# A change to a kernel

A Trainium2 kernel in raw Bass for eight cores. Each change is traced through the code before it is run; then its result is given, and at the end why.

## The kernel

This version passes the check below. Parts that the changes do not touch are left out, as marked.

~~~python
import numpy as np
from contextlib import ExitStack
import concourse.bass as bass
import concourse.mybir as mybir
from concourse.bass_utils import run_bass_kernel_spmd
F32 = mybir.dt.float32
BF16 = mybir.dt.bfloat16
I32 = mybir.dt.int32
AF = mybir.ActivationFunctionType
ALU = mybir.AluOpType
AX = mybir.AxisListType
D = 1024
DC = 8
TT = 512
TC = 4
HM = 4096
HF = 2048
# ... lines 18 to 41 stand in the diff
    dx = nc.dram_tensor("x", [S, D], F32, kind="ExternalInput")
    dy = nc.dram_tensor("y", [S, D], F32, kind="ExternalOutput")
# ... lines 44 to 57 left out
    d_id = nc.dram_tensor("ident_f32", [128, 128], F32, kind="ExternalInput")
    d_bconst = nc.dram_tensor("bconst", [128, 512], BF16, kind="ExternalInput")
    d_slot0 = nc.dram_tensor("slot0", [NSL, 2], I32, kind="ExternalInput")
# ... lines 61 to 67 stand in the diff
    ec1 = [nc.dram_tensor(f"ec1{h}", [NE * 128, 8192], BF16, kind="Internal") for h in "ab"]
    ec2 = [nc.dram_tensor(f"ec2{h}", [NE * 128, 8192], BF16, kind="Internal") for h in "ab"]
    sc1 = nc.dram_tensor("sc1", [128, 8 * HF], BF16, kind="Internal")
    sc2 = nc.dram_tensor("sc2", [128, 16 * D], BF16, kind="Internal")
    yd = nc.dram_tensor("yd", [NT, 128, 4096], BF16, kind="Internal")
    x1d = nc.dram_tensor("x1d", [S, D], F32, kind="Internal")
# ... lines 74 to 78 left out
    sb = lambda n, s, d=F32: ctx.enter_context(nc.sbuf_tensor(n, s, d))
    ident = sb("ident", [128, 128])
    bconst = sb("bconst_s", [128, 512], BF16)
    identb, tri, ones128 = bconst[:, 0:128], bconst[:, 128:256], bconst[:, 256:384]
    ones_b = bconst[0:1, 256:384]
    iotas = sb("iotas_s", [128, 64])
    IO_E, IO_E4, IO_P, IO_J = 0, 8, 16, 20
    rowsb = sb("rowsb", [1, 2048 + 16], BF16)
    rb2all = sb("rb2all", [NE + 1, 1024], BF16)
    w2kT = sb("w2kT", [NE + 1, S], BF16)
    routw = sb("routw", [128, 64], BF16)
    colsb = sb("colsb", [128, 128])
    CB_STATE, CB_GATE, CB_MLP1, CB_SB1 = 0, 8, 24, 56
# ... lines 92 to 95 left out
    hcol = sb("hcol", [128, 16])
    stx = sb("stx", [128, 48])
# ... lines 98 to 103 stand in the diff
    r01 = sb("r01", [128, 8])
    rr = sb("rr", [128, 4])
# ... lines 106 to 113 left out
    tmp = sb("tmp", [128, 32])
    w2k = sb("w2k", [128, 32])
    mb = sb("mb", [128, 32], BF16)
    runb = sb("runb", [128, 8])
# ... lines 118 to 134 left out
    at = lambda n, off, s, d=F32: nc.alloc_sbuf_tensor_at(n, s, d, offset=A0 + off * K)
    GW = at("GW", 0, [128, 16384], BF16)
    STW = at("STW", 32, [128, 8192], BF16)
    X0 = [at("X0a", 48, [128, 4096]), at("X0b", 64, [128, 4096])]
    Ftn = at("Ftn", 80, [128, 4096])
# ... lines 140 to 144 left out
    DR = [at(f"DR{i}", 144 + 2 * i, [128, 512]) for i in range(2)]
    Bys = [at(f"Bys{i}", 152 + 8 * i, [128, 4096], BF16) for i in range(2)]
# ... lines 147 to 160 stand in the diff
           [at("EW1ba", 48, [128, 8192], BF16), at("EW1bb", 64, [128, 8192], BF16)]]
    EW2 = [[at("EW2aa", 32, [128, 8192], BF16), at("EW2ab", 112, [128, 8192], BF16)],
# ... lines 163 to 165 left out
    RB = [at(f"RB{i}", 148 + i, [128, 16]) for i in range(2)]
    HE = [at(f"HE{i}", 152 + 8 * i, [128, 16 * GT], BF16) for i in range(2)]
# ... lines 168 to 170 left out
    HS = [at("HS0", 32, [128, 8192], BF16), at("HS1", 112, [128, 8192], BF16)]
    AC = [at(f"AC{i}", 80 + 4 * i, [128, D]) for i in range(4)]
# ... lines 173 to 186 stand in the diff
        c_pt0 c_pt1 c_pt2 c_xg0 c_xg1 c_w10a c_w10b c_w11a c_w11b c_w20a c_w20b c_w21a c_w21b
        c_f1a c_f1b c_f2a c_f2b
# ... lines 189 to 191 left out
    sm = {n: ctx.enter_context(nc.semaphore(n)) for n in names}
# ... lines 193 to 197 left out
    rows_t = lambda d, t: d.ap()[t * TT:(t + 1) * TT, :].rearrange("(tc p) f -> p tc f", p=128)
    fold = lambda buf: buf[:, :].rearrange("p (tc f) -> p tc f", f=D)
    chunk = lambda d, c: d.ap()[c * 128:(c + 1) * 128, :]
    on = lambda ap: bass.IndirectOffsetOnAxis(ap=ap, axis=0)
# ... lines 202 to 213 stand in the diff
    convs = [(ec[h].ap()[e * 128:(e + 1) * 128, :].rearrange("p (c n) -> p c n", n=1024),
              kcn(dw["rw1"].ap()[e], 0, h * 1024, 1024) if ec is ec1 else kcn(dw["rw2"].ap()[e], h * 1024, 0, 1024))
             for e in range(NE) for ec in (ec1, ec2) for h in range(2)]
# ... lines 217 to 221 left out
    def sync_program(q):
        q.dma_start(ident[:, :], d_id.ap()).then_inc(sm["c_id"], 16)
        q.dma_start(fold(X0[0]), rows_t(dx, 0)).then_inc(c_x[0], 16)
# ... lines 225 to 231 left out
        q.dma_start(Bys[0][:, 0:2 * D].bitcast(F32), dw["state_b"].ap()).then_inc(sm["c_sb"], 16)
        q.dma_start(sld.ap(), d_slot0.ap()).then_inc(sm["c_sl0"], 16)
        for t in range(NT):
            if t + 2 < NT:
                q.wait_ge(sm["v_tn"], t + 1)
                q.dma_start(fold(X0[t % 2]), rows_t(dx, t + 2)).then_inc(c_x[t % 2], 16)
            else:
                q.wait_ge(sm["v_tn"], t + 1)
                q.dma_start(fold(M[t % 2]), rows_t(dx, t % 2)).then_inc(sm[f"c_m{t % 2}"], 16)
            if t >= 1:
                q.wait_ge(sm["v_scan"], 8 * t)
# ... lines 243 to 303 stand in the diff
                q.wait_ge(sm["p_sh"], 16 * (t - 1))
            q.dma_start(XL[t % 2][:, :], xtd.ap()[t]).then_inc(sm[f"c_xl{t % 2}"], 16)
# ... lines 306 to 343 left out
    def gpsimd_program(g):
        def cast(i):
            dst, source = convs[i]
            g.dma_start(dst, source).then_inc(sm[f"c_cv{i // 4}"], 16)
# ... lines 348 to 365 left out
        for t in range(NT - 1):
            g.wait_ge(sm["p_state"], 16 * t + 1)
            if t < 2:
                for i in range(9 * t, 9 * t + 9):
                    src, k0, n0 = man[i]
                    g.dma_start(wcache.ap()[i].rearrange("p (c n) -> p c n", n=512),
                                kcn(dw[src].ap(), k0, n0, 512)).then_inc(sm["c_rc"], 16)
# ... lines 373 to 377 left out
        def scatter_ids(t):
            g.wait_ge(sm["v_idx"], t + 1)
            for n in range(TC * t, TC * t + TC):
                for i in range(2):
# ... lines 382 to 395 stand in the diff
        bound = g.to_reg(NE * 128 - 1)
        g.wait_ge(sm["c_sca"], 16 * 8 * NT)
# ... lines 398 to 417 left out
        def load_first(j, h):
# ... lines 419 to 425 stand in the diff
        def load_second(j, h):
            if j < 2:
                g.wait_ge(sm["v_tn4"], NT)
                g.wait_ge(sm["c_x1"], 16 * NT)
# ... lines 430 to 475 left out
    def tensor_program(pe):
        def piece(kind, t, i):
            g = RIDX[(kind, t, i)]
            pe.wait_ge(sm[f"c_r{g % NR}"], 16 * (g // NR + 1))
            return RS[g % NR]
# ... lines 481 to 515 left out
        def state(t, fo):
# ... lines 517 to 521 left out
            for which in range(2):
# ... lines 523 to 528 left out
                for kc in range(DC):
                    c0 = kc * 1024 + fo * 128
                    ins = pe.matmul(BK(4 + (2 * fo + which) % 4), STW[:, c0:c0 + 128],
# ... lines 532 to 605 stand in the diff
            pe.wait_ge(sm["v_fin"], 4 * (t + 1))
            for tc in range(TC):
                for kc in range(DC):
                    pe.matmul(BK(3)[:, tc * 8:tc * 8 + 8], xT[:, kc * 512 + tc * 128: kc * 512 + (tc + 1) * 128],
                              routw[:, kc * 8:(kc + 1) * 8], start=(kc == 0), stop=False)
                ins = pe.matmul(BK(3)[:, tc * 8:tc * 8 + 8], ones_b, rowsb[0:1, 2048:2048 + 8],
# ... lines 612 to 632 stand in the diff
        for fc in range(DC):
            tr1(0, fc)
        for t in range(NT):
# ... lines 636 to 642 left out
            for fo in range(8):
# ... lines 644 to 646 left out
                    tr1(t + 1, 5 + 2 * fo)
# ... lines 648 to 675 stand in the diff
        weights_t(NT - 1)
        tensor_experts(pe)
        tensor_shared(pe)
    def tensor_experts(pe):
        def transposed(j):
# ... lines 681 to 684 left out
            for q in range(2):
                if j >= 1:
                    pe.wait_ge(sm["a_he"], 16 * (j - 1) + 13 + q)
                for kk in range(4):
                    for h in range(2):
                        ins = pe.transpose(BKB(q)[:, kk * GT + h * 128:kk * GT + (h + 1) * 128],
# ... lines 691 to 734 left out
    def tensor_shared(pe):
# ... lines 736 to 749 left out
        for t in range(NT):
# ... lines 751 to 753 left out
            for tc in range(TC):
                for fh in range(2):
                    n = 8 * t + 2 * tc + fh
                    bk = 4 + n % 4
# ... lines 758 to 762 left out
                    pe.matmul(BK(bk), w2kT[:, t * TT + tc * 128:t * TT + (tc + 1) * 128],
                              rb2all[:, fh * 512:(fh + 1) * 512], start=False, stop=True).then_inc(sm["p_sw2"], 1)
    def scalar_program(s):
        def xnf(t, fc):
            s.wait_ge(sm["p_tr1"], 8 * t + fc + 1)
            s.activation(XNF[:, fc * 512:(fc + 1) * 512], BK(fc % 4), AF.Identity,
                         scale=colsb[:, CB_N1W + fc:CB_N1W + fc + 1],
                         bias=colsb[:, CB_N1B + fc:CB_N1B + fc + 1]).then_inc(sm["a_xnf"], 1)
# ... lines 771 to 785 stand in the diff
            xnf(0, fc)
        for t in range(NT):
            for fo in range(8):
                s.wait_ge(sm["p_gate"], 16 * t + fo + 1)
                s.activation(BK(fo % 4), BK(fo % 4), AF.Silu,
                             bias=colsb[:, CB_GATE + fo:CB_GATE + fo + 1]).then_inc(sm["a_silu"], 1)
            for fo in range(8):
                s.wait_ge(sm["p_gate"], 16 * t + 8 + fo + 1)
                s.activation(Bgg[:, fo * 512:(fo + 1) * 512], BK(fo % 4), AF.Silu,
                             bias=colsb[:, CB_GATE + 8 + fo:CB_GATE + 8 + fo + 1]).then_inc(sm["a_gg"], 1)
# ... lines 796 to 798 left out
            else:
                s.wait_ge(sm["v_scan"], 8 * t)
            s.activation(dtmp[:, :], BK(7), AF.Exp, bias=bbar[:, 0:1])
            s.drain()
            s.activation(drep[:, :], dtmp[:, :], AF.Ln, bias=1.0).then_inc(sm["a_ds"], 1)
            s.drain()
            s.activation(darep[:, :], drep[:, :], AF.Exp, scale=-1.0).then_inc(sm["a_da"], 1)
            if t + 1 < NT:
                s.wait_ge(sm["v_xg"], 8 * (t + 1))
# ... lines 808 to 828 stand in the diff
            if j >= 2:
                s.wait_ge(sm["p_e2"], 4 * (j - 1))
            for hc in range(16):
                s.wait_ge(sm["p_e1"], 16 * j + hc + 1)
                s.activation(HE[par][:, hc * GT:(hc + 1) * GT], BK(hc % 4)[:, 0:GT], AF.Gelu,
                             bias=RB[par][:, hc:hc + 1]).then_inc(sm["a_he"], 1)
        for t in range(NT):
            for hc in range(16):
                s.wait_ge(sm["p_sh"], 16 * t + hc + 1)
# ... lines 838 to 843 left out
    def vector_program(v):
        def newton(dst, var, n):
            v.tensor_scalar(nv[:, 0:n], var, EPS, None, ALU.add)
            v.drain()
            v.tensor_scalar(ni[:, 0:n], nv[:, 0:n].bitcast(I32), 1, None, ALU.logical_shift_right)
            v.drain()
            v.tensor_scalar(dst.bitcast(I32), ni[:, 0:n], -1.0, 1597463007.0, ALU.mult, ALU.add)
            v.drain()
            for _ in range(3):
                v.scalar_tensor_tensor(nt_[:, 0:n], dst, -0.5, dst, ALU.mult, ALU.mult)
                v.drain()
                v.tensor_tensor(nt_[:, 0:n], nt_[:, 0:n], nv[:, 0:n], ALU.mult)
                v.drain()
                v.scalar_tensor_tensor(dst, nt_[:, 0:n], 1.5, dst, ALU.add, ALU.mult)
                v.drain()
        def stats(src, st, mv):
            for tc in range(TC):
                for h in range(2):
                    v.bn_stats(st[:, tc * 12 + 6 * h: tc * 12 + 6 * h + 6],
                               src[:, tc * 1024 + 512 * h: tc * 1024 + 512 * (h + 1)])
            v.drain()
            aggregate(st, mv)
        def aggregate(st, mv):
            for tc in range(TC):
                v.bn_aggr(mv[:, tc * 2:tc * 2 + 2], st[:, tc * 12:tc * 12 + 12])
            v.drain()
        def normed(dst, src, mean, scale):
            for tc in range(TC):
                ins = v.tensor_scalar(dst[:, tc * 1024:(tc + 1) * 1024], src[:, tc * 1024:(tc + 1) * 1024],
                                      mean[tc], scale[tc], ALU.subtract, ALU.mult)
            return ins
        cols4 = lambda buf, c0, step=1: [buf[:, c0 + step * tc:c0 + step * tc + 1] for tc in range(TC)]
# ... lines 876 to 900 left out
        def normed0(t):
            if t >= 1:
                v.wait_ge(sm["p_tr1"], 8 * t)
            normed(Ftn, X0[t % 2], cols4(mean0, TC * t), cols4(r01, 4 * (t % 2))).then_inc(sm["v_tn"], 1)
        def to_bf16(t, fc):
# ... lines 906 to 966 stand in the diff
        v.memset(rb2all[:, :], 0.0)
# ... lines 968 to 972 left out
        for fc in range(DC):
            to_bf16(0, fc)
        for t in range(NT):
# ... lines 976 to 997 left out
            if t + 2 < NT:
# ... lines 999 to 1004 stand in the diff
                    if t >= 2:
# ... lines 1006 to 1011 stand in the diff
                                       ALU.add, ALU.mult).then_inc(sm["v_u"], 1)
                v.wait_ge(sm["p_state"], 16 * t + 2 * fo + 2)
                v.drain()
                v.scalar_tensor_tensor(DR[fo % 2][:, :], BK(4 + (2 * fo + 1) % 4), bias, UR[fo % 2][:, :],
                                       ALU.add, ALU.mult).then_inc(sm["v_dbu"], 1)
# ... lines 1017 to 1022 left out
                v.tensor_tensor_scan(Bys[par][:, fo * 512:(fo + 1) * 512], darep[:, :], DR[fo % 2][:, :], init,
                                     ALU.mult, ALU.add).then_inc(sm["v_scan"], 1)
            v.drain()
# ... lines 1026 to 1048 stand in the diff
        vector_tables(v)
        vector_experts(v)
        vector_shared(v, newton)
    def vector_routing(v):
        g3 = lambda buf: buf[:, 0:32].rearrange("p (c e) -> p c e", e=NE)
        per_c = lambda buf, c0: buf[:, c0:c0 + TC].unsqueeze(2).to_broadcast([128, TC, NE])
        per_e = lambda buf, c0: buf[:, c0:c0 + NE].unsqueeze(1).to_broadcast([128, TC, NE])
# ... lines 1056 to 1066 left out
        def logits_max(t):
            lg = BK(3)[:, 0:32].rearrange("p (c e) -> p c e", e=NE)
            v.wait_ge(sm["p_rt"], t + 1)
            v.reduce_max(smr[:, 0:4], lg, axis=AX.X)
            v.drain()
            v.tensor_tensor(g3(px), lg, per_c(smr, 0), ALU.subtract).then_inc(sm["v_sub"], 1)
        def routed(t):
            w1c = wts[:, TC * t:TC * t + TC]
            w2c = wts[:, NCH + TC * t:NCH + TC * t + TC]
            v.wait_ge(sm["a_exp"], t + 1)
            v.reduce_sum(smr[:, 4:8], g3(px), axis=AX.X)
            v.drain()
            v.reciprocal(smr[:, 8:12], smr[:, 4:8])
            v.drain()
            v.tensor_tensor(g3(px), g3(px), per_c(smr, 8), ALU.mult)
            v.drain()
            first_of_max(px, w1c, tmp, oh1)
            v.scalar_tensor_tensor(px[:, :], oh1[:, :], -2.0, px[:, :], ALU.mult, ALU.add)
            v.drain()
            first_of_max(px, w2c, tmp, oh2)
            v.tensor_tensor(mb[:, :], oh1[:, :], oh2[:, :], ALU.add).then_inc(sm["v_mb"], 1)
            if t >= 1:
                v.wait_ge(sm["p_wt"], t)
            v.tensor_tensor(g3(w2k), g3(oh1), w1c.unsqueeze(2).to_broadcast([128, TC, NE]), ALU.mult)
            v.tensor_tensor(g3(tmp), g3(oh2), w2c.unsqueeze(2).to_broadcast([128, TC, NE]), ALU.mult)
# ... lines 1092 to 1102 stand in the diff
            v.reduce_sum(smr[:, 16:20], g3(oh1), axis=AX.X)
            v.reduce_sum(smr[:, 20:24], g3(oh2), axis=AX.X)
            v.drain()
            v.tensor_copy(ridx[:, TC * t:TC * t + TC], smr[:, 16:20])
            v.tensor_copy(ridx[:, NCH + TC * t:NCH + TC * t + TC], smr[:, 20:24]).then_inc(sm["v_idx"], 1)
# ... lines 1108 to 1252 left out
def kernel(**inputs):
    S = inputs["L0_attn_x"].shape[1]
# ... lines 1255 to 1260 left out
~~~

## The check

Each version is built for the chip and then run in the instruction-level simulator with its race detector on. The run must end, and the outputs must be finite and agree with the reference within bounds. A version can fail by a data race, a semaphore race, a deadlock, NaN or inf, wrong values, a read of memory that it has not written, or a refusal by the build. The simulator fills memory that was never written with NaN and refuses most reads of bytes that still belong to an earlier tile.

## Change 1, to the kernel above

~~~diff
--- before.py
+++ after.py
@@ -18,24 +18,28 @@
 NE = 8
 EPS = 1e-5
 GT = 256
-NR = 5
+NR = 4
 FAR = 1 << 20
 def _ring_pieces():
     man = [("out_w", 0, nh * 512) for nh in range(2)]
     man += [("mlp_w1", 0, q * 512) for q in range(8)]
     man += [("mlp_w2", kq * 1024, fh * 512) for fh in range(2) for kq in range(4)]
     return man
-def _ring_order(NT):
+def _ring_order(NP):
     order = [("out", 0, nh) for nh in range(2)]
-    for t in range(NT):
-        order += [("mlp1", t, q) for q in range(8)]
-        if t + 1 < NT:
-            order += [("out", t + 1, nh) for nh in range(2)]
-        order += [("mlp2", t, i) for i in range(8)]
+    for p in range(NP):
+        order += [("mlp1", p, q) for q in range(4)]
+        order += [("mlp2", p, i) for i in (0, 1, 4, 5)]
+        order += [("mlp1", p, q) for q in (4, 5)]
+        if p + 1 < NP:
+            order += [("out", p + 1, nh) for nh in range(2)]
+        order += [("mlp1", p, q) for q in (6, 7)]
+        order += [("mlp2", p, i) for i in (2, 3, 6, 7)]
     return order
 def build(S):
     NT = S // TT
     NCH = S // 128
+    NP = NT // 2
     NG = (2 * S) // GT + NE - 1
     NSL = NE * S + NG * GT
     nc = bass.Bass("TRN2", target_bir_lowering=False)
@@ -61,7 +65,7 @@
     d_pairs = nc.dram_tensor("pairs", [128, 4 * NCH], I32, kind="ExternalInput")
     d_iota = nc.dram_tensor("iotas", [128, 64], F32, kind="ExternalInput")
     man = _ring_pieces()
-    ring = _ring_order(NT)
+    ring = _ring_order(NP)
     RIDX = {k: g for g, k in enumerate(ring)}
     NPIECE = len(man)
     wcache = nc.dram_tensor("wcache", [NPIECE, 128, 4096], BF16, kind="Internal")
@@ -98,6 +102,11 @@
     sta = sb("sta", [128, 48])
     mvx = sb("mvx", [128, 8])
     mva = sb("mva", [128, 8])
+    stb = sb("stb", [128, 48])
+    sty = sb("sty", [128, 48])
+    stz = sb("stz", [128, 48])
+    mvb = sb("mvb", [128, 8])
+    rn = [sb(f"rn{i}", [128, 4]) for i in range(2)]
     mean0 = sb("mean0", [128, NCH])
     r0 = sb("r0", [128, NCH])
     r1 = sb("r1", [128, 4])
@@ -147,14 +156,16 @@
     drep = at("drep", 168, [128, 512])
     darep = at("darep", 170, [128, 512])
     dtmp = at("dtmp", 172, [128, 512])
-    RS = [at(f"RS{i}", 8 * i if i < 4 else 112, [128, 4096], BF16) for i in range(NR)]
+    RS = [at(f"RS{i}", 8 * i, [128, 4096], BF16) for i in range(NR)]
     H1 = [at("H1a", 32, [128, 8192], BF16), at("H1b", 136, [128, 8192], BF16)]
-    M = [at("M0", 48, [128, 4096]), at("M1", 64, [128, 4096])]
-    XB = at("XB", 96, [128, 4096])
-    x2T = at("x2T", 120, [128, 4096], BF16)
+    M = [at(f"M{i}", o, [128, 4096]) for i, o in enumerate((48, 64, 96, 152))]
+    Ftn2 = at("Ftn2", 80, [128, 4096])
+    XB = [at("XB", 80, [128, 4096]), at("XBz", 48, [128, 4096])]
+    x2T = [at("x2Ta", 112, [128, 4096], BF16), at("x2Tb", 120, [128, 4096], BF16)]
     xT = at("xT", 128, [128, 4096], BF16)
-    ysL = [at(f"ysL{i}", 152 + 8 * i, [128, 4096], BF16) for i in range(2)]
     tn4 = at("tn4", 168, [128, 4096], BF16)
+    ys0 = [at("ys0a", 152, [128, 4096], BF16), at("ys0b", 112, [128, 4096], BF16)]
+    ysn = [at("ysna", 128, [128, 4096], BF16), at("ysnb", 168, [128, 4096], BF16)]
     t3 = at("t3", 152, [128, NG * 8])
     t4 = at("t4", 154, [128, NG * 8])
     EW1 = [[at("EW1aa", 0, [128, 8192], BF16), at("EW1ab", 16, [128, 8192], BF16)],
@@ -173,14 +184,16 @@
     XR = [at(f"XR{i}", 96 + 4 * i, [128, D]) for i in range(3)]
     GA = [at(f"GA{i}", o, [128, D]) for i, o in enumerate((108, 128, 132, 136, 140, 144, 168, 172))]
     XL = [at("XL0", 160, [128, 4096], BF16), at("XL1", 152, [128, 4096], BF16)]
-    h1 = lambda c, o0, o1: H1[c // 16][:, (c % 16) * 512 + o0:(c % 16) * 512 + o1]
+    h1 = lambda side, c, o0, o1: H1[side][:, (c % 16) * 512 + o0:(c % 16) * 512 + o1]
+    xb = lambda t: XB[1] if t == NT - 1 else XB[0]
+    ysl = lambda t: ys0[t] if t < 2 else ysn[t % 2]
     psum = ctx.enter_context(nc.psum_tensor("pall", [128, 4096], F32))
     BK = lambda i: psum[:, 512 * i:512 * (i + 1)]
     BKB = lambda i: psum[:, 512 * i:512 * (i + 1)].bitcast(BF16)
     names = """c_id c_col c_qb c_qgb c_sl0 c_g0 c_g1 c_g2 c_g3 c_s0 c_s1 c_x0 c_x1l c_ys0 c_ys1
-        c_rc c_r0 c_r1 c_r2 c_r3 c_r4 c_m0 c_m1 c_xb c_yl0 c_yl1 c_x1 c_xn c_xt c_sca c_sb
+        c_rc c_r0 c_r1 c_r2 c_r3 c_m0 c_m1 c_m2 c_m3 c_xb c_xbz c_yl0 c_yl1 c_x1 c_xn c_xt c_sca c_sb
         c_cv0 c_cv1 c_cv2 c_cv3 c_cv4 c_cv5 c_cv6 c_cv7 c_cv8
-        p_tr1 p_gate p_delta p_state p_out p_tr2 p_h1 p_m2k p_mlp p_tr3 p_rt p_rank p_wt
+        p_tr1 p_gate p_delta p_state p_out p_tr2 p_h1 p_mlp p_tr3 p_rt p_rank p_wt
         a_xnf a_silu a_gg a_ds a_da a_x2 a_h1 a_exp a_wt
         v_bbar v_wbar v_tn v_xnb v_xg v_u v_dbu v_scan v_mid v_tn2 v_bout v_x1 v_tn4 v_fin
         v_sub v_mb v_w2k v_idx v_one v_tab0 v_tab
@@ -202,12 +215,12 @@
     kcn = lambda d, r0_, c0, n: d[r0_:r0_ + 1024, c0:c0 + n].rearrange("(c p) n -> p c n", p=128)
     PNO = {"out": 0, "mlp1": 2, "mlp2": 10}
     def piece_used(g):
-        kind, t, i = ring[g]
+        kind, p, i = ring[g]
         if kind == "out":
-            return sm["p_out"], 8 * t + 4 * i + 4
+            return sm["p_out"], 16 * p + 8 + 4 * i + 4
         if kind == "mlp1":
-            return sm["p_h1"], 32 * t + 4 * i + 4
-        return sm["p_m2k"], 8 * t + i + 1
+            return sm["p_h1"], 64 * p + 8 * i + 8
+        return sm["p_mlp"], 32 * p + 16 * (i % 4 // 2) + 8 + 4 * (i // 4) + 4
     cols = [(CB_STATE, "state_b_c", 8), (CB_GATE, "gate_b_c", 16), (CB_MLP1, "mlp_b1_c", 32), (CB_SB1, "sb1_c", 16),
             (CB_N1W, "n1w_c", 8), (CB_N1B, "n1b_c", 8), (CB_N2W, "n2w_c", 8), (CB_N2B, "n2b_c", 8)]
     NQB, NCOL, NQGB = 16 * 3, 16 * len(cols), 16 * 6
@@ -243,61 +256,81 @@
                 q.dma_start(yd.ap()[t - 1], Bys[(t - 1) % 2][:, :]).then_inc(sm[f"c_ys{(t - 1) % 2}"], 16)
         q.wait_ge(sm["c_ys0"], 16 * (NT // 2))
         q.wait_ge(sm["v_xg"], 8 * (NT - 1) + 1)
-        q.dma_start(ysL[0][:, :], yd.ap()[0]).then_inc(sm["c_yl0"], 16)
+        q.dma_start(ysl(0)[:, :], yd.ap()[0]).then_inc(sm["c_yl0"], 16)
         q.wait_ge(sm["c_rc"], 16 * NPIECE)
-        for g, (kind, t, i) in enumerate(ring):
+        for g, (kind, p, i) in enumerate(ring):
             if g == 0:
                 q.wait_ge(sm["p_gate"], 16 * NT)
-            elif g == NR - 1:
-                q.wait_ge(sm["p_delta"], NT)
             if g >= NR:
                 q.wait_ge(*piece_used(g - NR))
             q.dma_start(RS[g % NR][:, :], wcache.ap()[PNO[kind] + i]).then_inc(sm[f"c_r{g % NR}"], 16)
-            if g == NR - 1:
-                q.wait_ge(sm["v_xg"], 8 * NT)
-                q.dma_start(fold(XB), rows_t(dx, 0)).then_inc(sm["c_xb"], 16)
-            elif g == NR + 1:
-                q.wait_ge(sm["v_scan"], 8 * NT)
-                q.dma_start(yd.ap()[NT - 1], Bys[1][:, :]).then_inc(sm["c_ys1"], 16)
-                q.wait_ge(sm["c_ys1"], 16 * (NT // 2))
-                q.dma_start(ysL[1][:, :], yd.ap()[1]).then_inc(sm["c_yl1"], 16)
+            if g == 1:
+                q.wait_ge(sm["p_delta"], NT)
+                q.wait_ge(sm["c_ys1"], 16)
+                q.dma_start(ysl(1)[:, :], yd.ap()[1]).then_inc(sm["c_yl1"], 16)
             if g >= NR:
                 moves(q, *ring[g - NR])
         sync_last(q)
-    def moves(q, kind, t, i):
-        if kind == "out" and i == 1 and t >= 1 and t + 1 < NT:
-            q.wait_ge(sm["p_out"], 8 * t + 8)
-            q.dma_start(ysL[(t + 1) % 2][:, :], yd.ap()[t + 1]).then_inc(sm[f"c_yl{(t + 1) % 2}"], 16)
-        if kind == "mlp1" and t >= 1 and i == 2:
-            leave_x1(q, t - 1)
-        if kind == "mlp1" and t >= 1 and i == 4:
-            leave_norm(q, t - 1)
-        if kind == "mlp1" and t >= 1 and i == 7:
-            leave_xt(q, t - 1)
+    def moves(q, kind, p, i):
+        a, b = 2 * p, 2 * p + 1
+        if kind == "mlp1" and i == 0 and p == 0:
+            q.wait_ge(sm["v_scan"], 8 * NT)
+            q.dma_start(yd.ap()[NT - 1], Bys[1][:, :]).then_inc(sm["c_ys1"], 16)
+            q.wait_ge(sm["v_xg"], 8 * NT)
+            q.dma_start(fold(M[2]), rows_t(dx, 2)).then_inc(sm["c_m2"], 16)
+            q.wait_ge(sm["c_ys1"], 16 * (NT // 2))
+            q.wait_ge(sm["p_out"], 8)
+            q.dma_start(fold(M[3]), rows_t(dx, 3)).then_inc(sm["c_m3"], 16)
+        if kind == "mlp1" and i == 0 and p >= 1:
+            leave_x1(q, a - 2)
+        if kind == "mlp1" and i == 1 and p >= 1:
+            leave_norm(q, a - 2)
+        if kind == "mlp1" and i == 3:
+            if p >= 1:
+                leave_xt(q, a - 2)
+                leave_x1(q, b - 2)
+                leave_norm(q, b - 2)
+                leave_xt(q, b - 2)
+            if p + 1 < NP:
+                if p >= 1:
+                    q.wait_ge(sm["c_xn"], 16 * a)
+                    q.wait_ge(sm["p_tr3"], 4 * a)
+                q.dma_start(ysl(b + 2)[:, :], yd.ap()[b + 2]).then_inc(sm["c_yl1"], 16)
+                if p >= 1:
+                    q.wait_ge(sm["c_xt"], 16 * a)
+                    q.wait_ge(sm["p_rt"], a)
+                q.dma_start(ysl(a + 2)[:, :], yd.ap()[a + 2]).then_inc(sm["c_yl0"], 16)
+        if kind == "mlp1" and i == 7:
+            if p + 1 < NP:
+                q.wait_ge(sm["p_tr2"], 8 * (b + 3))
+            q.dma_start(fold(xb(a)), rows_t(dx, a)).then_inc(sm["c_xb"], 16)
+            if p + 1 == NP:
+                q.dma_start(fold(xb(b)), rows_t(dx, b)).then_inc(sm["c_xbz"], 16)
     def leave_x1(q, t):
         q.wait_ge(sm["v_x1"], t + 1)
-        q.dma_start(rows_t(x1d, t), fold(XB)).then_inc(sm["c_x1"], 16)
-        if t + 2 < NT:
-            q.dma_start(fold(M[t % 2]), rows_t(dx, t + 2)).then_inc(sm[f"c_m{t % 2}"], 16)
+        q.dma_start(rows_t(x1d, t), fold(xb(t))).then_inc(sm["c_x1"], 16)
+        if t + 4 < NT:
+            q.dma_start(fold(M[t % 4]), rows_t(dx, t + 4)).then_inc(sm[f"c_m{t % 4}"], 16)
     def leave_norm(q, t):
         q.wait_ge(sm["v_tn4"], t + 1)
         q.dma_start(rows_t(xnd, t), fold(tn4)).then_inc(sm["c_xn"], 16)
-        if t + 1 < NT:
+        if t % 2 == 0 and t + 2 < NT:
             q.wait_ge(sm["c_x1"], 16 * (t + 1))
-            q.dma_start(fold(XB), rows_t(dx, t + 1)).then_inc(sm["c_xb"], 16)
+            q.dma_start(fold(xb(t + 1)), rows_t(dx, t + 1)).then_inc(sm["c_xb"], 16)
     def leave_xt(q, t):
         q.wait_ge(sm["v_fin"], 4 * (t + 1))
         q.dma_start(xtd.ap()[t], xT[:, :]).then_inc(sm["c_xt"], 16)
     def sync_last(q):
         q.wait_ge(sm["c_cv0"], 64)
-        q.wait_ge(sm["p_mlp"], 8 * NT)
+        q.wait_ge(sm["p_mlp"], 32 * NP)
         for h in range(2):
             q.dma_start(EW1[0][h][:, :], ec1[h].ap()[0:128, :]).then_inc(c_f1[h], 16)
         for h in range(2):
             q.dma_start(EW2[0][h][:, :], ec2[h].ap()[0:128, :]).then_inc(c_f2[h], 16)
-        leave_x1(q, NT - 1)
-        leave_norm(q, NT - 1)
-        leave_xt(q, NT - 1)
+        for t in (NT - 2, NT - 1):
+            leave_x1(q, t)
+            leave_norm(q, t)
+            leave_xt(q, t)
         q.wait_ge(sm["c_xt"], 16 * NT)
         def load_tile(t):
             if t >= 2:
@@ -382,14 +415,18 @@
                     k = i * NCH + n
                     g.indirect_dma_start(out=sld.ap(), out_offset=on(ridx[:, k:k + 1]),
                                          in_=pairs[:, 2 * k:2 * k + 2], in_offset=None).then_inc(sm["c_sca"], 16)
-        for t in range(NT):
-            g.wait_ge(sm["p_h1"], 32 * t + 16)
-            cast(15 + 2 * t)
-            cast(16 + 2 * t)
-            if t == 0:
-                cast(31)
-            if t >= 1:
-                scatter_ids(t - 1)
+        for p in range(NP):
+            for k in range(4):
+                g.wait_ge(sm["p_h1"], 64 * p + 16 * k + 8)
+                if 4 * p + k < 15:
+                    cast(15 + 4 * p + k)
+                if p == 0 and k in (1, 3):
+                    cast(30 + k // 2)
+                if p >= 1 and k == 2:
+                    scatter_ids(2 * p - 2)
+            if p >= 1:
+                scatter_ids(2 * p - 1)
+        scatter_ids(NT - 2)
         scatter_ids(NT - 1)
         gpsimd_experts(g, cast)
     def gpsimd_experts(g, cast):
@@ -419,7 +456,8 @@
             if j >= 2:
                 g.wait_ge(sm["p_e1"], 16 * (j - 2) + 8 * (h + 1))
             else:
-                g.wait_ge(sm["v_x1"], NT)
+                g.wait_ge(sm["v_tn4"], NT)
+                g.wait_ge(sm["c_x1"], 16 * NT)
             g.indirect_dma_start(out=EW1[j % 2][h][:, :], out_offset=None, in_=ec1[h].ap(),
                                  in_offset=on(widx[:, j:j + 1]),
                                  bounds_check=bound, oob_is_err=False).then_inc(c_w1[j % 2][h], 16)
@@ -532,74 +570,83 @@
                                     (Bgg if which else Bxg)[:, kc * 512:(kc + 1) * 512],
                                     start=(kc == 0), stop=(kc == DC - 1))
                 ins.then_inc(sm["p_state"], 1)
-        def out(t):
-            pe.wait_ge(sm[f"c_yl{t % 2}"], 16 * (t // 2 + 1))
+        def out(p, side):
+            t = 2 * p + side
+            pe.wait_ge(sm[f"c_yl{side}"], 16 * (p + 1))
             for nh in range(2):
-                ws = piece("out", t, nh)
+                ws = piece("out", p, nh)
                 for tc in range(TC):
                     n = 4 * nh + tc
                     if n >= 2:
                         pe.wait_ge(sm["v_mid"], 8 * t + n - 2 + 1)
                     elif t == 0:
                         pe.wait_ge(sm["a_gg"], 8 * NT)
-                    elif n == 0:
-                        pe.wait_ge(sm["a_x2"], 8 * t)
-                        if t >= 3:
-                            pe.wait_ge(sm["a_wt"], t - 2)
-                    elif t >= 2:
-                        pe.wait_ge(sm["v_sub"], t - 1)
+                    elif side == 1:
+                        pe.wait_ge(sm["v_mid"], 8 * t - 1 + n)
+                    elif p >= 2:
+                        pe.wait_ge(sm["v_fin"], 4 * t - 8)
                     for kc in range(DC):
-                        pe.matmul(BK(2 + n % 2), ysL[t % 2][:, kc * 512 + tc * 128: kc * 512 + (tc + 1) * 128],
+                        pe.matmul(BK(2 + n % 2), ysl(t)[:, kc * 512 + tc * 128: kc * 512 + (tc + 1) * 128],
                                   ws[:, kc * 512:(kc + 1) * 512], start=(kc == 0), stop=False)
                     pe.matmul(BK(2 + n % 2), ones_b, rowsb[0:1, nh * 512:(nh + 1) * 512],
                               start=False, stop=True).then_inc(sm["p_out"], 1)
         def tr2(t):
             pe.wait_ge(sm["v_tn2"], t + 1)
+            if t >= 2:
+                pe.wait_ge(sm["a_h1"], 32 * (t - t % 2))
             if t >= 1:
-                pe.wait_ge(sm["a_h1"], 32 * t)
+                pe.wait_ge(sm["a_x2"], 8 * t)
             for fc in range(DC):
                 if fc >= 3:
                     pe.wait_ge(sm["a_x2"], 8 * t + fc - 3 + 1)
                 for tcj in range(TC):
                     ins = pe.transpose(BK(fc % 3)[:, tcj * 128:(tcj + 1) * 128],
-                                       Ftn[:, tcj * 1024 + fc * 128: tcj * 1024 + (fc + 1) * 128], ident[:, :])
+                                       Ftn2[:, tcj * 1024 + fc * 128: tcj * 1024 + (fc + 1) * 128], ident[:, :])
                 ins.then_inc(sm["p_tr2"], 1)
-        def mlp1(t, q):
-            ws = piece("mlp1", t, q)
+        def mlp1(p, q):
+            ws = piece("mlp1", p, q)
             if q == 0:
-                pe.wait_ge(sm["a_x2"], 8 * (t + 1))
-            for fl in range(4):
-                hc = 4 * q + fl
-                if hc >= 2:
-                    pe.wait_ge(sm["a_h1"], 32 * t + hc - 2 + 1)
-                for kc in range(DC):
-                    ins = pe.matmul(BK(hc % 2), ws[:, kc * 512 + fl * 128:kc * 512 + (fl + 1) * 128],
-                                    x2T[:, kc * 512:(kc + 1) * 512], start=(kc == 0), stop=(kc == DC - 1))
-                ins.then_inc(sm["p_h1"], 1)
-        def mlp2(t, fh):
-            if fh == 0:
-                pe.wait_ge(sm["a_h1"], 32 * (t + 1))
-                if t >= 1:
-                    pe.wait_ge(sm["v_fin"], 4 * t)
-            for kq in range(4):
-                ws = piece("mlp2", t, 4 * fh + kq)
-                for tc in range(TC):
-                    if fh == 1 and kq == 0:
-                        pe.wait_ge(sm["v_bout"], 8 * t + tc + 1)
-                    for k in range(8):
-                        ins = pe.matmul(BK(4 + tc), h1(8 * kq + k, tc * 128, (tc + 1) * 128),
-                                        ws[:, k * 512:(k + 1) * 512], start=(kq == 0 and k == 0), stop=False)
-                ins.then_inc(sm["p_m2k"], 1)
+                pe.wait_ge(sm["a_x2"], 16 * (p + 1))
+            for side in range(2):
+                for fl in range(4):
+                    n = 64 * p + 8 * q + 4 * side + fl
+                    if n >= 2:
+                        pe.wait_ge(sm["a_h1"], n - 1)
+                    for kc in range(DC):
+                        ins = pe.matmul(BK(n % 2), ws[:, kc * 512 + fl * 128:kc * 512 + (fl + 1) * 128],
+                                        x2T[side][:, kc * 512:(kc + 1) * 512], start=(kc == 0), stop=(kc == DC - 1))
+                    ins.then_inc(sm["p_h1"], 1)
+        def mlp2(p, hh, side, fh):
+            bank = 0 if p == NP - 1 and hh == 1 and side == 1 and fh == 1 else 4
+            ws = [piece("mlp2", p, 4 * fh + 2 * hh + k) for k in range(2)]
+            pe.wait_ge(sm["a_h1"], 64 * p + 32 * hh + 28 + 4 * side)
             for tc in range(TC):
-                pe.matmul(BK(4 + tc), ones_b, rowsb[0:1, 1024 + fh * 512:1024 + (fh + 1) * 512],
-                          start=False, stop=True).then_inc(sm["p_mlp"], 1)
+                n = 32 * p + 16 * hh + 8 * side + 4 * fh + tc
+                if bank == 4 and n >= 4:
+                    pe.wait_ge(sm["v_bout"], n - 3)
+                if bank == 4 and n % 16 == 0 and p >= 1:
+                    pe.wait_ge(sm["v_fin"], 4 * (2 * p - 1))
+                if bank == 4 and n % 32 == 16 and p >= 1:
+                    pe.wait_ge(sm["a_wt"], 2 * p)
+                for k in range(16):
+                    last = hh == 0 and k == 15
+                    ins = pe.matmul(BK(bank + tc), h1(side, k, tc * 128, (tc + 1) * 128),
+                                    ws[k // 8][:, (k % 8) * 512:(k % 8 + 1) * 512], start=(k == 0), stop=last)
+                if hh == 1:
+                    ins = pe.matmul(BK(bank + tc), ones_b, rowsb[0:1, 1024 + fh * 512:1024 + (fh + 1) * 512],
+                                    start=False, stop=True)
+                ins.then_inc(sm["p_mlp"], 1)
         def tr3(t):
+            bank = 4 * (1 - t % 2)
             pe.wait_ge(sm["v_tn4"], t + 1)
+            pe.wait_ge(sm["v_bout"], 16 * (t + 1 + (1 - t % 2)))
+            if t % 2:
+                pe.wait_ge(sm["v_sub"], t)
             for i in range(4):
                 for fc in (2 * i, 2 * i + 1):
                     for tcj in range(TC):
                         o = (fc % 2) * 512 + tcj * 128
-                        ins = pe.transpose(BKB(4 + i)[:, o:o + 128],
+                        ins = pe.transpose(BKB(bank + i)[:, o:o + 128],
                                            tn4[:, tcj * 1024 + fc * 128: tcj * 1024 + (fc + 1) * 128], identb)
                 ins.then_inc(sm["p_tr3"], 1)
         def router(t):
@@ -612,21 +659,20 @@
                                 start=False, stop=True)
             ins.then_inc(sm["p_rt"], 1)
         def rank(t):
+            bk = 4 if t % 2 else 2
             pe.wait_ge(sm["v_mb"], t + 1)
             for c in range(TC):
                 for b in range(c):
-                    pe.matmul(BK(3)[:, c * 8:c * 8 + 8], ones128, mb[:, b * 8:b * 8 + 8], start=(b == 0), stop=False)
-                pe.matmul(BK(3)[:, c * 8:c * 8 + 8], tri, mb[:, c * 8:c * 8 + 8], start=(c == 0), stop=True)
+                    pe.matmul(BK(bk)[:, c * 8:c * 8 + 8], ones128, mb[:, b * 8:b * 8 + 8], start=(b == 0), stop=False)
+                pe.matmul(BK(bk)[:, c * 8:c * 8 + 8], tri, mb[:, c * 8:c * 8 + 8], start=(c == 0), stop=True)
             for c in range(TC):
-                ins = pe.matmul(BK(3)[:, 32:40], ones128, mb[:, c * 8:c * 8 + 8], start=(c == 0), stop=(c == TC - 1))
+                ins = pe.matmul(BK(bk)[:, 32:40], ones128, mb[:, c * 8:c * 8 + 8], start=(c == 0), stop=(c == TC - 1))
             ins.then_inc(sm["p_rank"], 1)
         def weights_t(t):
+            bk = 5 if t % 2 else 1
             pe.wait_ge(sm["v_w2k"], t + 1)
-            pe.wait_ge(sm["a_x2"], 8 * min(t + 3, NT))
-            if t >= 1:
-                pe.wait_ge(sm["a_wt"], t)
             for tc in range(TC):
-                ins = pe.transpose(BK(2)[0:8, tc * 128:(tc + 1) * 128], w2k[:, tc * 8:tc * 8 + 8], ident[:, :])
+                ins = pe.transpose(BK(bk)[0:8, tc * 128:(tc + 1) * 128], w2k[:, tc * 8:tc * 8 + 8], ident[:, :])
             ins.then_inc(sm["p_wt"], 1)
         pe.wait_ge(sm["c_id"], 16)
         pe.wait_ge(sm["v_tn"], 1)
@@ -648,28 +694,53 @@
                 if not more and fo == 3:
                     pe.wait_ge(sm["c_qb"], NQB)
                     pe.wait_ge(sm["c_qgb"], NQGB)
-                    out(0)
+                    out(0, 0)
+                    out(0, 1)
         tr2(0)
-        for t in range(NT):
-            for q in range(5):
-                mlp1(t, q)
-            if t >= 1:
-                tr3(t - 1)
-            mlp1(t, 5)
-            mlp1(t, 6)
-            if t >= 1:
-                router(t - 1)
-            mlp1(t, 7)
-            if t + 1 < NT:
-                out(t + 1)
-            mlp2(t, 0)
-            if t >= 1:
-                rank(t - 1)
-            if t + 1 < NT:
-                tr2(t + 1)
-            mlp2(t, 1)
-            if t >= 1:
-                weights_t(t - 1)
+        tr2(1)
+        for p in range(NP):
+            pa, pb, na, nb = 2 * p - 2, 2 * p - 1, 2 * p + 2, 2 * p + 3
+            mlp1(p, 0)
+            mlp1(p, 1)
+            if p >= 1:
+                tr3(pa)
+            mlp1(p, 2)
+            if p >= 1:
+                router(pa)
+            mlp1(p, 3)
+            mlp2(p, 0, 0, 0)
+            if p >= 1:
+                tr3(pb)
+            mlp2(p, 0, 0, 1)
+            if p >= 1:
+                router(pb)
+            mlp2(p, 0, 1, 0)
+            if p >= 1:
+                rank(pa)
+                weights_t(pa)
+            mlp2(p, 0, 1, 1)
+            mlp1(p, 4)
+            mlp1(p, 5)
+            if p >= 1:
+                rank(pb)
+                weights_t(pb)
+            if p + 1 < NP:
+                out(p + 1, 0)
+                out(p + 1, 1)
+            mlp1(p, 6)
+            mlp1(p, 7)
+            mlp2(p, 1, 0, 0)
+            if p + 1 < NP:
+                tr2(na)
+            mlp2(p, 1, 0, 1)
+            if p + 1 < NP:
+                tr2(nb)
+            mlp2(p, 1, 1, 0)
+            mlp2(p, 1, 1, 1)
+        tr3(NT - 2)
+        router(NT - 2)
+        rank(NT - 2)
+        weights_t(NT - 2)
         tr3(NT - 1)
         router(NT - 1)
         rank(NT - 1)
@@ -771,15 +842,26 @@
         def to_x2(t):
             for fc in range(DC):
                 s.wait_ge(sm["p_tr2"], 8 * t + fc + 1)
-                s.activation(x2T[:, fc * 512:(fc + 1) * 512], BK(fc % 3), AF.Identity,
+                s.activation(x2T[t % 2][:, fc * 512:(fc + 1) * 512], BK(fc % 3), AF.Identity,
                              scale=colsb[:, CB_N2W + fc:CB_N2W + fc + 1],
                              bias=colsb[:, CB_N2B + fc:CB_N2B + fc + 1]).then_inc(sm["a_x2"], 1)
+        def gelus(p, q):
+            for side in range(2):
+                for fl in range(4):
+                    n = 64 * p + 8 * q + 4 * side + fl
+                    hc = 4 * q + fl
+                    if n == 4:
+                        s.wait_ge(sm["v_scan"], 8 * NT)
+                    s.wait_ge(sm["p_h1"], n + 1)
+                    s.activation(h1(side, hc, 0, 512), BK(n % 2), AF.Gelu,
+                                 bias=colsb[:, CB_MLP1 + hc:CB_MLP1 + hc + 1]).then_inc(sm["a_h1"], 1)
         def exp_logits(t):
             s.wait_ge(sm["v_sub"], t + 1)
             s.activation(px[:, :], px[:, :], AF.Exp).then_inc(sm["a_exp"], 1)
         def keep_weights(t):
             s.wait_ge(sm["p_wt"], t + 1)
-            s.activation(w2kT[0:8, t * TT:(t + 1) * TT], BK(2)[0:8, :], AF.Identity).then_inc(sm["a_wt"], 1)
+            s.activation(w2kT[0:8, t * TT:(t + 1) * TT], BK(5 if t % 2 else 1)[0:8, :],
+                         AF.Identity).then_inc(sm["a_wt"], 1)
         s.wait_ge(sm["c_col"], NCOL)
         s.wait_ge(sm["v_one"], 1)
         for fc in range(DC):
@@ -808,21 +890,26 @@
                 for fc in range(DC):
                     xnf(t + 1, fc)
         to_x2(0)
-        for t in range(NT):
-            for hc in range(32):
-                if t == 0 and hc == 16:
-                    s.wait_ge(sm["v_scan"], 8 * NT)
-                s.wait_ge(sm["p_h1"], 32 * t + hc + 1)
-                s.activation(h1(hc, 0, 512), BK(hc % 2), AF.Gelu,
-                             bias=colsb[:, CB_MLP1 + hc:CB_MLP1 + hc + 1]).then_inc(sm["a_h1"], 1)
-            if t >= 1:
-                exp_logits(t - 1)
-            if t + 1 < NT:
-                to_x2(t + 1)
-            if t >= 1:
-                keep_weights(t - 1)
-        exp_logits(NT - 1)
-        keep_weights(NT - 1)
+        to_x2(1)
+        for p in range(NP):
+            for q in range(4):
+                gelus(p, q)
+            if p >= 1:
+                exp_logits(2 * p - 2)
+                exp_logits(2 * p - 1)
+                keep_weights(2 * p - 2)
+            for q in range(4, 6):
+                gelus(p, q)
+            if p >= 1:
+                keep_weights(2 * p - 1)
+            for q in range(6, 8):
+                gelus(p, q)
+            if p + 1 < NP:
+                to_x2(2 * p + 2)
+                to_x2(2 * p + 3)
+        for t in (NT - 2, NT - 1):
+            exp_logits(t)
+            keep_weights(t)
         for j in range(NG):
             par = j % 2
             s.wait_ge(sm[f"c_rb{par}"], 16 * (j // 2 + 1))
@@ -906,61 +993,72 @@
             v.wait_ge(sm["a_xnf"], 8 * t + fc + 1)
             v.tensor_copy(Bxn[:, fc * 512:(fc + 1) * 512], XNF[:, fc * 512:(fc + 1) * 512]).then_inc(sm["v_xnb"], 1)
         def residual(t):
-            v.wait_ge(sm[f"c_m{t % 2}"], 16 * (t // 2 + 1))
-            normed(M[t % 2], M[t % 2], cols4(mean0, TC * t), cols4(r0, TC * t))
+            v.wait_ge(sm[f"c_m{t % 4}"], 16 * (t // 4 + 1))
+            normed(M[t % 4], M[t % 4], cols4(mean0, TC * t), cols4(r0, TC * t))
             v.drain()
         def after_out(t):
-            m = M[t % 2]
+            m, st, mv = M[t % 4], (sta, stb)[t % 2], (mva, mvb)[t % 2]
             for n in range(8):
                 nh, tc = n // 4, n % 4
                 o = tc * 1024 + nh * 512
                 v.wait_ge(sm["p_out"], 8 * t + n + 1)
                 v.tensor_tensor(m[:, o:o + 512], BK(2 + n % 2), m[:, o:o + 512], ALU.add).then_inc(sm["v_mid"], 1)
                 v.drain()
-                v.bn_stats(sta[:, tc * 12 + 6 * nh:tc * 12 + 6 * nh + 6], m[:, o:o + 512])
-            v.drain()
-            aggregate(sta, mva)
-            newton(rr[:, :], mva[:, 1:8:2], 4)
+                v.bn_stats(st[:, tc * 12 + 6 * nh:tc * 12 + 6 * nh + 6], m[:, o:o + 512])
+            v.drain()
+            aggregate(st, mv)
+            newton(rn[t % 2][:, :], mv[:, 1:8:2], 4)
+        def normed2(t):
             if t >= 1:
                 v.wait_ge(sm["p_tr2"], 8 * t)
             else:
                 v.wait_ge(sm["p_tr1"], 8 * NT)
-            normed(Ftn, m, cols4(mva, 0, 2), cols4(rr, 0)).then_inc(sm["v_tn2"], 1)
-        def after_mlp(t, fh):
-            m = M[t % 2]
+            if t % 2 == 0 and t >= 2:
+                v.wait_ge(sm["c_x1"], 16 * (t - 2))
+            normed(Ftn2, M[t % 4], cols4((mva, mvb)[t % 2], 0, 2), cols4(rn[t % 2], 0)).then_inc(sm["v_tn2"], 1)
+        def after_mlp(p, hh, side, fh):
+            t = 2 * p + side
+            m, st = M[t % 4], (stx, sty)[side]
+            bank = 0 if p == NP - 1 and hh == 1 and side == 1 and fh == 1 else 4
             for tc in range(TC):
                 o = tc * 1024 + fh * 512
-                v.wait_ge(sm["p_mlp"], 8 * t + 4 * fh + tc + 1)
-                v.tensor_tensor(m[:, o:o + 512], BK(4 + tc), m[:, o:o + 512], ALU.add).then_inc(sm["v_bout"], 1)
-            v.drain()
-            for tc in range(TC):
-                o = tc * 1024 + fh * 512
-                v.bn_stats(stx[:, tc * 12 + 6 * fh:tc * 12 + 6 * fh + 6], m[:, o:o + 512])
-            v.drain()
+                v.wait_ge(sm["p_mlp"], 32 * p + 16 * hh + 8 * side + 4 * fh + tc + 1)
+                v.tensor_tensor(m[:, o:o + 512], BK(bank + tc), m[:, o:o + 512], ALU.add).then_inc(sm["v_bout"], 1)
+            v.drain()
+            if hh == 1:
+                for tc in range(TC):
+                    o = tc * 1024 + fh * 512
+                    v.bn_stats(st[:, tc * 12 + 6 * fh:tc * 12 + 6 * fh + 6], m[:, o:o + 512])
+                v.drain()
         def leave(t):
-            m = M[t % 2]
-            aggregate(stx, mvx)
+            m, x1 = M[t % 4], xb(t)
+            aggregate((stx, sty)[t % 2], mvx)
             newton(rr[:, :], mvx[:, 1:8:2], 4)
             normed(m, m, cols4(mvx, 0, 2), cols4(rr, 0))
             v.drain()
-            v.wait_ge(sm["c_xb"], 16 * (t + 1))
+            if t == NT - 1:
+                v.wait_ge(sm["c_xbz"], 16)
+            else:
+                v.wait_ge(sm["c_xb"], 16 * (t + 1))
             for tc in range(TC):
-                ins = v.tensor_tensor(XB[:, tc * 1024:(tc + 1) * 1024], XB[:, tc * 1024:(tc + 1) * 1024],
+                ins = v.tensor_tensor(x1[:, tc * 1024:(tc + 1) * 1024], x1[:, tc * 1024:(tc + 1) * 1024],
                                       m[:, tc * 1024:(tc + 1) * 1024], ALU.add)
             ins.then_inc(sm["v_x1"], 1)
             v.drain()
-            stats(XB, sta, mva)
-            newton(rr[:, :], mva[:, 1:8:2], 4)
+            stats(x1, stz, mvx)
+            newton(rr[:, :], mvx[:, 1:8:2], 4)
             if t >= 1:
                 v.wait_ge(sm["c_xn"], 16 * t)
                 v.wait_ge(sm["p_tr3"], 4 * t)
-            normed(tn4, XB, cols4(mva, 0, 2), cols4(rr, 0)).then_inc(sm["v_tn4"], 1)
+            normed(tn4, x1, cols4(mvx, 0, 2), cols4(rr, 0)).then_inc(sm["v_tn4"], 1)
+        def to_xt(t):
             if t >= 1:
                 v.wait_ge(sm["c_xt"], 16 * t)
                 v.wait_ge(sm["p_rt"], t)
+            bank = 4 * (1 - t % 2)
             for i in range(4):
                 v.wait_ge(sm["p_tr3"], 4 * t + i + 1)
-                v.tensor_copy(xT[:, i * 1024:(i + 1) * 1024], BKB(4 + i)).then_inc(sm["v_fin"], 1)
+                v.tensor_copy(xT[:, i * 1024:(i + 1) * 1024], BKB(bank + i)).then_inc(sm["v_fin"], 1)
             v.drain()
         logits_max, routed, ranked = vector_routing(v)
         v.memset(w2kT[:, :], 1.0)
@@ -999,6 +1097,7 @@
                 stats0(t + 2)
             if t == NT - 1:
                 residual(0)
+                residual(1)
             for fo in range(8):
                 if fo == 0:
                     v.wait_ge(sm["a_ds"], t + 1)
@@ -1006,6 +1105,8 @@
                         v.wait_ge(sm[f"c_ys{par}"], 16 * (t // 2))
                 if fo == 4 and t == NT - 1:
                     after_out(0)
+                    normed2(0)
+                    after_out(1)
                 bias = colsb[:, CB_STATE + fo:CB_STATE + fo + 1]
                 v.wait_ge(sm["p_state"], 16 * t + 2 * fo + 1)
                 v.scalar_tensor_tensor(UR[fo % 2][:, :], BK(4 + (2 * fo) % 4), bias, drep[:, :],
@@ -1026,23 +1127,51 @@
             if t + 1 < NT:
                 v.tensor_copy(hcol[:, par * 8:par * 8 + 8], Bys[par][:, 511:4096:512])
                 v.drain()
-        for t in range(NT):
-            if t >= 1:
-                after_mlp(t - 1, 1)
-                leave(t - 1)
-            if t + 1 < NT:
-                residual(t + 1)
-            if t >= 1:
-                logits_max(t - 1)
-            if t + 1 < NT:
-                after_out(t + 1)
-            if t >= 1:
-                routed(t - 1)
-            after_mlp(t, 0)
-            if t >= 1:
-                ranked(t - 1)
-        after_mlp(NT - 1, 1)
+        normed2(1)
+        for p in range(NP):
+            a, b, pa, pb = 2 * p, 2 * p + 1, 2 * p - 2, 2 * p - 1
+            if p >= 1:
+                to_xt(pa)
+                leave(pb)
+                logits_max(pa)
+            after_mlp(p, 0, 0, 0)
+            if p >= 1:
+                routed(pa)
+                to_xt(pb)
+            after_mlp(p, 0, 0, 1)
+            if p >= 1:
+                logits_max(pb)
+            after_mlp(p, 0, 1, 0)
+            if p >= 1:
+                ranked(pa)
+                routed(pb)
+            after_mlp(p, 0, 1, 1)
+            if p + 1 < NP:
+                residual(a + 2)
+                residual(b + 2)
+            if p >= 1:
+                ranked(pb)
+            if p + 1 < NP:
+                after_out(a + 2)
+                normed2(a + 2)
+                after_out(b + 2)
+            after_mlp(p, 1, 0, 0)
+            if p + 1 < NP:
+                normed2(b + 2)
+            after_mlp(p, 1, 0, 1)
+            if p + 1 < NP:
+                after_mlp(p, 1, 1, 0)
+                leave(a)
+            else:
+                leave(a)
+                after_mlp(p, 1, 1, 0)
+            after_mlp(p, 1, 1, 1)
+        to_xt(NT - 2)
         leave(NT - 1)
+        logits_max(NT - 2)
+        routed(NT - 2)
+        ranked(NT - 2)
+        to_xt(NT - 1)
         logits_max(NT - 1)
         routed(NT - 1)
         ranked(NT - 1)
@@ -1092,11 +1221,12 @@
             v.drain()
             v.tensor_tensor(w2k[:, :], w2k[:, :], tmp[:, :], ALU.add).then_inc(sm["v_w2k"], 1)
         def ranked(t):
+            bk = BK(4 if t % 2 else 2)
             v.wait_ge(sm["p_rank"], t + 1)
             v.drain()
-            v.tensor_tensor(g3(tmp), BK(3)[:, 0:32].rearrange("p (c e) -> p c e", e=NE), per_e(runb, 0), ALU.add)
-            v.drain()
-            v.tensor_tensor(runb[:, :], BK(3)[:, 32:40], runb[:, :], ALU.add)
+            v.tensor_tensor(g3(tmp), bk[:, 0:32].rearrange("p (c e) -> p c e", e=NE), per_e(runb, 0), ALU.add)
+            v.drain()
+            v.tensor_tensor(runb[:, :], bk[:, 32:40], runb[:, :], ALU.add)
             v.tensor_tensor(oh1[:, :], oh1[:, :], tmp[:, :], ALU.mult)
             v.tensor_tensor(oh2[:, :], oh2[:, :], tmp[:, :], ALU.mult)
             v.drain()
~~~

### Trace

1. The hunks in order.
 - Constants: NR 5→4; the ring is ordered per pair p (NP = NT//2).
 - SBUF: new stb, sty, stz, mvb, rn. RS has four slots at 0..32. M has four (48, 64, 96, 152), Ftn2 at 80, XB at 80 and XBz at 48, x2T at 112/120, ys0 at 152/112, ysn at 128/168.
 - Semaphores: c_r4 and p_m2k go; c_m2, c_m3, c_xbz come.
 - piece_used, the sync ring and moves, leave_*, sync_last are rewritten.
 - gpsimd: casts and scatter_ids per pair; load_first waits v_tn4 and c_x1.
 - PE: out, tr2, mlp1, mlp2, tr3, rank, weights_t and the main order.
 - ACT: to_x2, gelus, keep_weights. DVE: residual, after_out, normed2, after_mlp, leave, to_xt, main order, ranked's bank.

2. Sizes. [128,4096] F32 is 16K and BF16 8K per partition. M0 48–64, M1 64–80, Ftn2/XB 80–96, M2 96–112, x2Ta 112–120, x2Tb 120–128, xT/ysna 128–136, H1b 136–152, M3 152–168, tn4/ysnb 168–176, H1a 32–48, ys0a 152–160, ys0b 112–120. The added small tensors are about 0.7 KiB; A0 is unprinted, and growth is small.

3. Ring release with NT = 4 (M[3] loads rows of tile 3, so NT ≥ 4; S = 2048 gives NP = 2). Ring per pair: mlp1 0–3, mlp2 0,1,4,5, mlp1 4,5, out, mlp1 6,7, mlp2 2,3,6,7. PE use: mlp2(p,0,side,fh) uses 4fh+0,1. Last use of fh=0 in side 1: counts 32p+16hh+8..+12, and `32 * p + 16 * (i % 4 // 2) + 8 + 4 * (i // 4) + 4` gives 12 for i=0 and 16 for i=4. This fits. For mlp1, 64p+8i+8 fits. For out, side 1 is tile 2p+1: 16p+8+4i+4 fits. Does PE need more than 4 pieces live? mlp2 with hh=0 needs 0,1,4,5, exactly four slots, all loaded after mlp1 0–3 are released. Out needs 2. This holds.

4. Can sync block on moves while PE needs a later piece? At position g, moves of ring[g-4] follow the load of g. Initial: g=1 waits p_delta NT, c_ys1 16, then loads ysl(1)=ys0b at 112–120. moves(mlp1,0,0) comes after g=6 (g index: out0, out1, mlp1_0=2). It waits v_scan 8NT, p_out 8, c_ys1. g=4 waits p_out 12, g=5 p_out 16. PE's out(0,1) needs after_out(0), which needs residual's c_m0 and c_m1, loaded earlier. DVE at fo=4 of t=NT−1 performs after_out(0), normed2(0), after_out(1), then fo 4..7. PE calls out(0,0), out(0,1) in the last tile after fo==3, fitting. normed2(0) waits p_tr1 8NT, already met. v_scan 8NT then follows. No block here.

5. M2/M3 loads: M[3] at 152–168 overlaps ys0a (152–160) and Bys0/1 (152–168). It waits p_out 8 (tile 0's out finished with ys0a), and c_ys1 32, the last Bys1 store. Of Bys0's readers, the yd store of tile NT−2 is waited through c_ys0; the DVE hcol copy precedes v_scan. M2 at 96–112: buffers left out there; v_xg 8NT and v_scan 8NT are waited, and p_state completion is implied by v_scan. This closes as far as printed.

6. x2Ta at 112 overlaps ys0b, read by out(0,1). to_x2(0) on ACT writes after tr2(0), which is issued on PE after out(0,1). PE matmuls complete in program order, per the Trainium skill's TensorE page, so p_tr2 implies the reads ended. EW/other overlap is later. H1b at 136–152 and DR at 144–148, drep 168: gelu n==4 waits v_scan 8NT, the first side-1 write. H1a at 32–48 overlaps STW (32–48), read by state matmuls of the last tile; h1 comes after p_h1, later on PE. Ordered.

7. Ftn2 at 80: same bytes as Ftn. normed2(0) waits p_tr1 8NT. normed2(1) waits p_tr2 8. XB at 80: load at moves(mlp1,7,p=0) waits p_tr2 8·(b+3)=32, tr2(3) done. That wait sits in sync after ring index g+4. For p=0 ring: out0,1; 2–5 mlp1 0–3; 6–9 mlp2 0,1,4,5; 10,11 mlp1 4,5; 12,13 out; 14,15 mlp1 6,7; 16–19 mlp2 2,3,6,7; 20.. p=1 mlp1 0. moves of g=15 occur after loading g=19. PE's tr2(nb) comes after mlp2(0,1,0,1), which needs pieces 16–19 only, all loaded. DVE normed2(b+2) needs p_tr2 24 (tr2(2)), which follows mlp2(1,0,0). Good. XB waits p_tr2, after which the Ftn2 reads are finished.

8. ysn loads: moves(mlp1,3,p=0) occurs after loading g=9: ysl(3)=ysnb at 168–176, ysl(2)=ysna at 128–136. Prior holders: drep/darep/dtmp at 168–174, finished by v_scan 8NT (sync waited in moves of g=2). 128–136: unprinted holder. For p=1, b+2 does not exist. c_yl1 counts: tile 1 →16, tile 3 →32; out waits 16(p+1). Correct. c_yl0 likewise.
 tn4 at 168 is first written in leave(0), which DVE runs after after_mlp(0,1,1,0), a wait on p_mlp past PE's out(1,1). Safe. xT at 128 is written in to_xt(0) later. Safe.

9. yd.ap()[3] read: yd[NT−1] store then c_ys1 32 waited before. yd[2] store of tile 2 counts c_ys0 = 32 waited 16·(NT/2) at the beginning. yd[1]: c_ys1 ≥16; with NT=4, tile 3's store has not been issued. A wait at 16 for NT=4 is exact. For larger NT, tile 3's store could be in flight too, and c_ys1 waiting at 16 would be met by the earlier; each store presumably waited by the vector's c_ys reuse. Fine.

10. PSUM banks on PE. mlp1 uses 0/1, out and tr2 use 2/3 and 0–2, mlp2 uses 4–7.
 tr2(1) after tr2(0): waits a_x2 8. tr2(2): a_h1 ≥ 64 while bank 0/1 last written by mlp1(0,7), and a_x2 16; bank 2 last read by after_out(3) n=6 (v_mid 31): tr2(2) waits v_tn2 3, which comes after after_out(2) only, before after_out(3). PE out(1,1) n=6 writes bank 2 and is read by DVE in after_out(3). DVE order: after_out(a+2), normed2(a+2) [v_tn2=3], after_out(b+2), after_mlp(p,1,0,0). tr2(na) is issued after mlp2(p,1,0,0). Does mlp2(0,1,0,0) imply after_out(3) is done? n = 16..19: waits v_bout n−3 = 13..16, from after_mlp(0,0,1,1), which precedes after_out. So that does not order it. Its bank-2 read of tile 3, n=6, must be ordered otherwise before tr2(2), fc=2.

11. Other links to tr2(2) fc=2 writing BK(2): between out(1,1) and tr2(2), PE runs mlp1(0,6), mlp1(0,7), mlp2(0,1,0,0). Waits there: a_h1 (ACT), ring pieces. ACT's gelus wait only p_h1. Pieces: mlp1 6 and 7 are g=14,15, waiting piece_used(10), (11), p_h1. mlp2 2,3,6,7 are g=16–19: piece_used(12)=out0: p_out 28, (13): p_out 32, (14),(15): p_h1. p_out says PE finished, not that DVE read. moves between: moves(g=12..15) only after; moves of out do nothing. out(1,1)'s own waits: v_mid 8·3+n−1 = for n=7: 30, so n=5's read is finished; n=6 (v_mid 31) and n=7 (v_mid 32) are not covered. Is bank 2, read for v_mid 31, covered by normed2 or a_x2? tr2(2) waits v_tn2 3, a_h1 64, a_x2 16; fc=2 adds nothing. None comes after v_mid 31.

12. The same question for tile 1: tr2(0) with v_tn2 1, out(0,1) on PE, after_out(1) after normed2(0). out(0,1) n=6 finishes on PE before tr2(0); v_tn2 1 was signalled before after_out(1). tr2(0) has no a_h1 wait for t=0 and no a_x2 wait up to fc=2. After out(0,1) PE goes through remaining fo 4..7 states if out is called at fo==3: state needs UR/DR-side evacuation by DVE of banks 4–7, and DVE runs after_out(1) before fo=4. State's left-out wait (lines 517–528) plausibly awaits v_u/v_dbu for bank reuse; each state uses 2 banks of four, so state fo=6 needs v_u of fo=4, after after_out(1). That plausibly closes tile 1. Tile 3 has no such chain, since mlp2(0,1,0,0)'s v_bout reaches only 16, before after_out.

13. Does mlp2(0,1,0,0) with n=19 wait 16? `v_bout, n - 3` =16: the last of after_mlp(0,0,1,1), earlier in DVE order than after_out(2). Confirmed. Timing: DVE needs v_mid 31 soon after p_out 31, while PE does 16 mlp1 groups and one mlp2 block. In actual time the read has ended long before; yet nothing orders it, and a vector-clock detector sees PE writing BK(2) after DVE's read with no edge.

14. Transitive edges via other engines: ACT during mlp1 6,7 waits p_h1 only, and a_wt not at p=0. gpsimd casts wait p_h1. The sync loads of g=16–19 wait p_out/p_h1. No DVE signal. Bank 3 in pair 1: router(2) follows later v_tn4, closed. For bank 2 at fc=2 the missing edge stands.

15. Remaining places: tr3(0) uses banks 4–7 and waits v_bout 32; DVE reaches it after after_mlp(0,1,1,1). mlp2(1,0,0,0) then waits v_fin 4, but tr3(1) lies after and uses banks 0–3, waiting v_sub 1. The counts for tr3(0) and mlp2(1,0,0,0) agree. Deadlock is not seen: leave(1) needs c_xb 32, given by leave_norm(0), in moves(mlp1,1,p=1), whose PE pieces are already loaded.

16. Forecast: the build and counts hold, and the likely failure is an unordered DVE read of bank 2 (after_out(3), n=6) against PE's transpose in tr2(2), fc=2. The residual doubt is whether the detector credits some unseen line; every wait on that PE stretch is printed.

Verdict before the run: it fails with a data race (chance of passing: 24 in 100).

### Result

The version failed with a data race.

~~~text
PsumBankConflict: PSUM bank conflict (core 0): PE WRITE(pall) and the earlier DVE READ(pall) both use PSUM bank 2, partitions 0-31, and nothing orders them: the earlier instruction is DVE instruction #847 and engine PE is only synchronized with DVE instructions through #845.
Prior Instruction I-24209 : DVE TensorTensor out=[dt.float32@M3_70_set+2560:[[4096, 128], [1, 512]]] in=[dt.float32@pall_set+1024:[[4096, 128], [1, 512]], dt.float32@M3_70_set+2560:[[4096, 128], [1, 512]]] op=AluOpType.add  update:S[v_mid]++1
Current Instruction I-5892 :  PE Matmult out=[dt.float32@pall_set+1024:[[4096, 128], [1, 128]]] in=[dt.float32@ident_set:[[128, 128], [1, 128]], dt.float32@Ftn2_71_set+256:[[4096, 128], [1, 128]]] start_tensor_calc=True stop_tensor_calc=True is_transpose=True tile_size=(128, 128) tile_position=(0, 0) 
~~~

## Why change 1 failed

Another version passed the same check. Against the failing version (the hunks that bear on the fault; 4 others are left out):

~~~diff
--- before.py
+++ after.py
@@ -592,6 +592,7 @@
                               start=False, stop=True).then_inc(sm["p_out"], 1)
         def tr2(t):
             pe.wait_ge(sm["v_tn2"], t + 1)
+            pe.wait_ge(sm["v_mid"], 8 * (t + 2 - t % 2))
             if t >= 2:
                 pe.wait_ge(sm["a_h1"], 32 * (t - t % 2))
             if t >= 1:
~~~

The DVE access writes `M3_70_set+2560`. In `after_out`, `o = tc * 1024 + nh * 512`, so 2560 gives tc = 2, nh = 1, n = 6. It reads `BK(2 + n % 2)`, bank 2, and raises v_mid to 8·3 + 7 = 31 for tile 3. The PE access reads `Ftn2_71_set+256`, fc = 2, and writes `BK(fc % 3)`, bank 2. It is `tr2(2)`, since `tr2(3)` waits for v_tn2 4, signalled after `after_out(3)`. If NT is 8, M[3] also serves tile 7 and `tr2(6)` lacks the same order, but PE reaches `tr2(2)` first.

`tr2(2)` waits for v_tn2 3, which DVE signals in `normed2(a + 2)`, before `after_out(b + 2)`. Its a_h1 64 and a_x2 waits come from ACT, which waits for no v_mid itself and, through p_h1 from PE and v_scan from DVE, gets none past 30. PE's latest v_mid wait is in `out(1, 1)` at n = 7: `8 * t + n - 2 + 1` = 30, the n = 5 add. That fits the message, synchronized through #845 while the read is #847. The next mlp2 waits stop at v_bout 16, issued before `after_out(2)`.

The repair's `pe.wait_ge(sm["v_mid"], 8 * (t + 2 - t % 2))` asks for 32 at t = 2, so it cures the order. The message supplies the rule. The PSUM skill page says TensorE writes and VectorE reads of one bank and quadrant collide when they come at the same time, with no arbitration, so results on a chip could be wrong if DVE fell that far behind (not run).

The trace in hindsight. The forecast was right, and steps 10 to 13 decided it: v_mid 30 is reached, 31 is not, exactly the reported pair. Step 14 is false in "Bank 3 in pair 1: router(2)": at p = 1 the loop calls `router(pa)` with pa = 0, so it is `router(0)`. Its bank-3 write is still ordered, since `tr3(0)` waits for v_tn4 1, signalled by `leave(0)` after `after_out(3)`. Step 12 leaned on left-out lines of `state`, calling tile 1 "plausibly" closed; the failing run gave no report at `tr2(0)`, which PE runs before `tr2(2)`, so the detector held that read to be ordered; the repaired wait asks for v_mid 16 there too. Steps 5 and 8 rested partly on unprinted buffers. Step 3 takes NT = 4, which no printed line gives: the guard `if 4 * p + k < 15` leaves anything out only where p reaches 3, which points to NT = 8. Step 5's c_ys1 32, step 8's "For p=1, b+2 does not exist" and step 9's counts rest on that 4; the reported pair does not. Step 10's "mlp2 uses 4–7" leaves out the last pair's final block, which has `bank = 0`. Step 16's doubt about the detector is settled: it reported the pair.

To carry over. When the work of two tiles is interleaved over shared PSUM banks, check that the wait before a bank's next writer covers the last read of the later tile, not only the signal that its own input is ready.
